# Start-up of a raw-semaphore attention and expert-routing kernel: split first row loads, split LayerNorm statistics, TensorE warm-up, reordered SP and GpSimd start

A Trainium2 kernel in raw Bass, reviewed for correctness before it was run.

## The reference

~~~python
import numpy as np
import jax
import jax.numpy as jnp
def _softmax(x, axis=-1):
    return jax.nn.softmax(x, axis=axis)
def _gelu(x):
    return jax.nn.gelu(x, approximate=True)
def _silu(x):
    return jax.nn.silu(x)
def _sigmoid(x):
    return jax.nn.sigmoid(x)
def _layernorm(x, axis=-1, eps=1e-05):
    m = jnp.mean(x, axis=axis, keepdims=True)
    v = jnp.var(x, axis=axis, keepdims=True)
    return (x - m) / jnp.sqrt(v + eps)
def _scatter_add(tgt, idx, src, axis=0):
    return tgt.at[idx].add(src)
def _segment_sum(src, seg, n):
    return jax.ops.segment_sum(src, seg, n)
kernel_name = 'mk_seq_preln_d1_jaxref_r8_4bca52'
def setup_inputs(seed: int=0):
    np.random.seed(seed)
    _w = jnp.asarray
    def _L0_attn_setup():
        import jax, jax.numpy as jnp
        import numpy as np
        ROPE_BASE = 10000.0
        def _rope_tables(T, head_dim, dtype):
            inv_freq = 1.0 / ROPE_BASE ** (jnp.arange(0, head_dim, 2, dtype=jnp.float32) / head_dim)
            freqs = jnp.arange(T, dtype=jnp.float32)[:, None] * inv_freq[None, :]
            freqs = jnp.repeat(freqs, 2, axis=-1)
            return (jnp.cos(freqs).astype(dtype), jnp.sin(freqs).astype(dtype))
        def _rotate_half(x):
            x = x.reshape(x.shape[:-1] + (-1, 2))
            x1, x2 = (x[..., 0], x[..., 1])
            return jnp.stack((-x2, x1), axis=-1).reshape(x.shape[:-2] + (-1,))
        def _apply_rope(x, cos, sin):
            return x * cos[None, None] + _rotate_half(x) * sin[None, None]
        key = jax.random.key(seed)
        k1, k2, k3 = jax.random.split(key, 3)
        B, T, C = (4, 256, 128)
        x = jax.random.normal(k1, (B, T, C), dtype=jnp.float32)
        W_attn = jax.random.normal(k2, (C, 3 * C), dtype=jnp.float32) * 0.02
        W_proj = jax.random.normal(k3, (C, C), dtype=jnp.float32) * 0.02
        return {'x': x, 'W_attn': W_attn, 'W_proj': W_proj}
    _L0_attn_in = _L0_attn_setup()
    def _L0_ffn_setup():
        import jax, jax.numpy as jnp
        import numpy as np
        from jax.scipy.special import logsumexp
        EPS = 1e-06
        SINKHORN_ITERS = 8
        TEMPERATURE = 1.0
        def sinkhorn(logits):
            t = jnp.log(jnp.clip(logits, EPS)) / TEMPERATURE
            for _ in range(SINKHORN_ITERS):
                t = t - logsumexp(t, axis=-2, keepdims=True)
                t = t - logsumexp(t, axis=-1, keepdims=True)
            return jnp.exp(t)
        key = jax.random.key(seed)
        k1, k2, k3 = jax.random.split(key, 3)
        b, n, d, e, h = (4, 512, 128, 8, 1)
        x = jax.random.normal(k1, (b, n, d), dtype=jnp.float32)
        gate_w = jax.random.normal(k2, (h, d, e), dtype=jnp.float32)
        experts = jax.random.normal(k3, (e, d, d), dtype=jnp.float32) * 0.02
        return {'x': x, 'gate_w': gate_w, 'experts': experts}
    _L0_ffn_in = _L0_ffn_setup()
    _d = {'L0_attn_x': _L0_attn_in['x'], 'L0_attn_W_attn': _L0_attn_in['W_attn'], 'L0_attn_W_proj': _L0_attn_in['W_proj'], 'L0_ffn_gate_w': _L0_ffn_in['gate_w'], 'L0_ffn_experts': _L0_ffn_in['experts']}
    _x0 = _d['L0_attn_x']
    _d['L0_attn_x'] = jax.random.normal(jax.random.fold_in(jax.random.key(seed), 1), (8, 512, 128), dtype=_x0.dtype)
    del _x0
    return _d
def reference(L0_attn_x, L0_attn_W_attn, L0_attn_W_proj, L0_ffn_gate_w, L0_ffn_experts):
    def _L0_attn_ref(x, W_attn, W_proj):
        import jax, jax.numpy as jnp
        import numpy as np
        ROPE_BASE = 10000.0
        def _rope_tables(T, head_dim, dtype):
            inv_freq = 1.0 / ROPE_BASE ** (jnp.arange(0, head_dim, 2, dtype=jnp.float32) / head_dim)
            freqs = jnp.arange(T, dtype=jnp.float32)[:, None] * inv_freq[None, :]
            freqs = jnp.repeat(freqs, 2, axis=-1)
            return (jnp.cos(freqs).astype(dtype), jnp.sin(freqs).astype(dtype))
        def _rotate_half(x):
            x = x.reshape(x.shape[:-1] + (-1, 2))
            x1, x2 = (x[..., 0], x[..., 1])
            return jnp.stack((-x2, x1), axis=-1).reshape(x.shape[:-2] + (-1,))
        def _apply_rope(x, cos, sin):
            return x * cos[None, None] + _rotate_half(x) * sin[None, None]
        B, T, C = x.shape
        n_head = 16
        hd = C // n_head
        qkv = x @ W_attn
        q, k, v = jnp.split(qkv, 3, axis=-1)
        q = q.reshape(B, T, n_head, hd).transpose(0, 2, 1, 3)
        k = k.reshape(B, T, n_head, hd).transpose(0, 2, 1, 3)
        v = v.reshape(B, T, n_head, hd).transpose(0, 2, 1, 3)
        cos, sin = _rope_tables(T, hd, x.dtype)
        q = _apply_rope(q, cos, sin)
        k = _apply_rope(k, cos, sin)
        att = jnp.einsum('bhqd,bhkd->bhqk', q, k) * (1.0 / jnp.sqrt(jnp.array(hd, dtype=x.dtype)))
        causal = jnp.tril(jnp.ones((T, T), dtype=bool))
        att = jnp.where(causal[None, None], att, jnp.array(-jnp.inf, dtype=att.dtype))
        att = jax.nn.softmax(att, axis=-1)
        y = jnp.einsum('bhqk,bhkd->bhqd', att, v)
        y = y.transpose(0, 2, 1, 3).reshape(B, T, C)
        return y @ W_proj
    def _L0_ffn_ref(x, gate_w, experts):
        import jax, jax.numpy as jnp
        import numpy as np
        from jax.scipy.special import logsumexp
        EPS = 1e-06
        SINKHORN_ITERS = 8
        TEMPERATURE = 1.0
        def sinkhorn(logits):
            t = jnp.log(jnp.clip(logits, EPS)) / TEMPERATURE
            for _ in range(SINKHORN_ITERS):
                t = t - logsumexp(t, axis=-2, keepdims=True)
                t = t - logsumexp(t, axis=-1, keepdims=True)
            return jnp.exp(t)
        b, n, d = x.shape
        h, _, e = gate_w.shape
        m = n // e
        xh = x[:, None]
        gate_logits = jnp.einsum('bhnd,hde->bhne', xh, gate_w)
        gates = sinkhorn(gate_logits)
        g = jnp.swapaxes(gates, -1, -2)
        gv, idx = jax.lax.top_k(g, m)
        gate_values = jnp.swapaxes(gv, -1, -2)
        routed_indices = jnp.swapaxes(idx, -1, -2)
        hard_gates = (gate_values > 0.5).astype(x.dtype)
        bi = jnp.arange(b)[:, None, None, None]
        hi = jnp.arange(h)[None, :, None, None]
        routed = xh[bi, hi, routed_indices]
        experts4 = experts[:, None, :, :]
        out = jnp.einsum('bhmei,ehio->bhmeo', routed, experts4)
        out = out * hard_gates[..., None]
        y = jnp.zeros_like(xh).at[bi, hi, routed_indices].set(out)
        return y[:, 0]
    x = L0_attn_x
    x = x + _L0_attn_ref(_layernorm(x, axis=-1), L0_attn_W_attn, L0_attn_W_proj)
    x = x + _L0_ffn_ref(_layernorm(x, axis=-1), L0_ffn_gate_w, L0_ffn_experts)
    return x
_drawn_inputs = setup_inputs
def setup_inputs(seed=0):
    import zlib
    import numpy as np
    out = dict(_drawn_inputs(seed))
    spreads = {}
    factors = {'L0_attn_W_attn': 5.65, 'L0_attn_W_proj': 3.685}
    for name, (base, spread) in spreads.items():
        noise = np.random.default_rng([zlib.crc32(name.encode()), seed]).standard_normal(out[name].shape)
        drawn = base * np.exp(spread * noise) if base else spread * noise
        out[name] = jnp.asarray(drawn.astype(out[name].dtype))
    for name, factor in factors.items():
        out[name] = (out[name] * factor).astype(out[name].dtype)
    return out
~~~

## The kernel before

This version passed the check below.

Parts that the change does not touch are left out, as marked.

~~~python
import numpy as np
import concourse.bass as bass
from concourse import mybir
from contextlib import ExitStack
F32 = mybir.dt.float32
F16 = mybir.dt.float16
BF16 = mybir.dt.bfloat16
U32 = mybir.dt.uint32
ACT = mybir.ActivationFunctionType
ALU = mybir.AluOpType
AX = mybir.AxisListType
B, T, C = 8, 512, 128
H, HD = 16, 8
E = 8
P = 128
TB = T // P
PAIRS = H // 2
TOPK = T // E
SINKHORN_ITERS = 8
MID = B * E - 2
LN_EPS = 1e-5
CLIP_EPS = 1e-6
Q_PART = [0, 0, 0, 1, 1, 2]
K_PART = [1, 0, 2, 0, 1, 0]
SLOTS = [[slice(0, 3), slice(3, 5), slice(5, 6)], [slice(1, 6, 2), slice(0, 5, 4), slice(2, 3)]]
PRODUCTS = len(Q_PART)
HEAD_ROWS = len(Q_PART) * HD
ROWS_K = 2 * HEAD_ROWS
MAX_ROW = ROWS_K
ALL_K = MAX_ROW + 8
VS = HD + 1
VKB = H * VS + 32
STEP = [("w", 8), ("n", 0), ("n", 1), ("v", 0), ("u", 0), ("w", 9), ("x", 0), ("u", 1), ("u", 2),
        ("v", 3), ("u", 3), ("mx", 0), ("v", 1), ("v", 2), ("u", 4), ("c", 0), ("x", 1), ("u", 5),
        ("c", 1), ("u", 6), ("c", 2), ("x", 2), ("u", 7), ("c", 3), ("c", 4), ("c", 5), ("x", 3),
        ("ot", 0), ("c", 6), ("u", 8), ("c", 7), ("u", 9), ("x", 4)]
LAST_V = [i for kind, i in STEP if kind == "v"][-1]
EXTRAS = {(0, 1): "xnT n", (0, 2): "q n", (0, 3): "qs n", (0, 4): "k n", (1, 0): "ks n",
          (1, 1): "yT p", (1, 2): "proj p", (1, 3): "v n", (2, 4): "xn2T p", (3, 2): "logits p"}
ROTATE = {(0, "c", 4): 0, (1, "u", 2): 1}
CUT = {(1, "x", 0): (0, 0), (1, "v", 1): (1, 0), (1, "c", 1): (1, 1), (1, "u", 6): (0, 1),
       (1, "x", 3): (1, 2)}
CUT_V = {(1, "c", 4): (0, 2)}
PART_ORDER = [(0, 0), (1, 0), (1, 1), (0, 1), (1, 2), (0, 2)]
SUBTRACT = {(1, "u", 2): (1, 0), (1, "u", 3): (0, 0), (1, "c", 1): (0, 1), (1, "u", 6): (1, 1)}
NORMALIZE = (0, "w", 9)
# ... lines 47 to 49 left out
UNITS = [[(3, i, 0)] for i in range(4)] + [[(2, i, 0), (0, i, 3 * P)] for i in range(4)] + \
        [[(1, 2 * i, 0), (1, 2 * i + 1, 2 * P)] for i in range(2)]
NU = len(UNITS)
CHUNKS = [[(i, 0, 0)] for i in range(4)] + [[(i, 1, 0), (i, 3, 3 * P)] for i in range(4)] + \
         [[(2 * i, 2, 0), (2 * i + 1, 2, 2 * P)] for i in range(2)]
NC = len(CHUNKS)
AT = {(i, kb): (c, col) for c, parts in enumerate(CHUNKS) for i, kb, col in parts}
BANK = [0, 1, 2, 0, 1, 2, 0, 1, 2, 1]
BACK = [4, 2, 4, 3, 3, 3, 3, 3, 3, 2]
NZ = 8
ZEROED = {0: 2, 1: 6, 3: 6, 2: 8}
# ... lines 61 to 71 left out
MISC = _shared_bank_order()
MISC_START = ["xnT n"]
MISC_END = ["ot3 p", "yT p", "proj p", "xn2T p", "logits p"]
PREV = sum(m.endswith("p") for m in MISC)
NEXT = sum(m.endswith("n") for m in MISC)
DIRECT = 5
STORED = DIRECT * TB
SHARE = [[3], [3], [3], [2, 3], [2, 3]]
OTHERS = [[t for t in range(TB) if t not in own] for own in SHARE]
DENSE_END, DENSE_SINK = 3, SINKHORN_ITERS
# ... lines 82 to 101 left out
def build(nc, x_in, w_qkv, w_swap, w_proj, gate_w, experts, rope, tri, ident, small, out):
    ctx = ExitStack()
    with ctx:
        def sb(name, shape, dt=F32):
            return ctx.enter_context(nc.sbuf_tensor(name, shape, dt))
        def sem(name):
            return ctx.enter_context(nc.semaphore(name))
        YS = sb("YS", [P, 22 * E * C])
# ... lines 110 to 119 left out
        KZ = [[arena([P, PAIRS, T], BF16) for h in range(2)] for i in range(2)]
        QP = [arena([P, PAIRS, T], BF16) for i in range(2)]
        PT = [arena([P, NC, T]) for i in range(2)]
        assert STORED * E * C <= taken[0] <= 22 * E * C
        WQKV = sb("WQKV", [P, 3 * C])
        WSWAP = sb("WSWAP", [P, 2 * C])
        WPROJ = sb("WPROJ", [P, C])
        WGATE = sb("WGATE", [P, E])
        WEXP = sb("WEXP", [P, E, C])
        ROPE = sb("ROPE", [P, 4, T])
        TRI = sb("TRI", [P, T])
        IDF = sb("IDF", [P, P])
        IDB = sb("IDB", [P, P], BF16)
        SMALL = sb("SMALL", [P, T + 2 * B * E - 2 + E])
        RANKC = sb("RANKC", [P, 2 * B * E - 2], BF16)
        ONES = sb("ONES", [P, P])
        NHALF = sb("NHALF", [P, B * TB])
        ONER = sb("ONER", [2, PAIRS // 2, T], BF16)
        X = sb("X", [P, B * TB, C])
        LG = sb("LG", [P, B * TB, E])
        VP = [sb(f"VP{i}", [P, TB * VKB]) for i in range(2)]
        XN = sb("XN", [P, TB, C])
        XNT = sb("XNT", [P, T])
        ST = sb("ST", [P, B * TB, 6])
        MV = sb("MV", [P, B * TB, 2])
        RSTD = sb("RSTD", [P, B * TB])
        SHIFT = sb("SHIFT", [P, B * TB])
        TC = sb("TC", [P, T])
        TS = sb("TS", [P, T])
        RES = [sb(f"RES{w}", [P, T]) for w in range(2)]
        PARTS = [sb(f"PARTS{w}", [P, 3, T], BF16) for w in range(2)]
        MX = [sb(f"MX{i}", [P, 16]) for i in range(2)]
        NMX = sb("NMX", [P, 8, 2, 2], BF16)
        JUNK = [sb(f"JUNK{i}", [P, T], BF16) for i in range(3)]
        OT = sb("OT", [P, T])
        RSUM = sb("RSUM", [P, TB, 4])
        Y = sb("Y", [P, TB, C])
        YT = sb("YT", [P, T])
# ... lines 158 to 163 left out
        KT = sb("KT", [P, B, TB, E])
        PROD = sb("PROD", [P, 2, TB, B * E // 2])
        GATES = sb("GATES", [P, TB, B, E])
        SCALED = sb("SCALED", [P, B, TB, E])
        RINV = sb("RINV", [P, B * TB])
        RSC = sb("RSC", [P, B * TB])
        CSUM = sb("CSUM", [P, B, E])
        CSC = sb("CSC", [P, B, E])
        GT = [sb(f"GT{i}", [B * E, T]) for i in range(2)]
        TOPV = [sb(f"TOPV{i}", [B * E, 8]) for i in range(2)]
        TOPI = sb("TOPI", [B * E, TOPK], U32)
        TOPF = sb("TOPF", [B * E, 2, TOPK])
        IT = sb("IT", [P, B * E // 2])
        TOKEN = sb("TOKEN", [P, T], F16)
        OH = [sb(f"OH{i}", [P, T], BF16) for i in range(4)]
        RT = sb("RT", [B * E, T])
        KEY = sb("KEY", [P, TB * B, E])
        KMAX = sb("KMAX", [P, B * TB])
        HARD = sb("HARD", [P, B * TB, E])
        OPEN = sb("OPEN", [P, TB * B, E])
        W = sb("W", [P, TB * B * E])
        XS = [sb(f"XS{i}", [P, T]) for i in range(2)]
        WY = [YS[:, E * C * n:E * C * n + E * C].rearrange("p (e c) -> p e c", e=E)
# ... lines 187 to 190 left out
        CHB = ctx.enter_context(nc.psum_tensor("CHB", [P, 3 * T], F32))
        ROWB = ctx.enter_context(nc.psum_tensor("ROWB", [P, 3 * T], F32))
        CH = [CHB[:, T * i:T * i + T] for i in range(3)]
        ROWP = [ROWB[:, T * i:T * i + T] for i in range(3)]
        PVB = ctx.enter_context(nc.psum_tensor("PVB", [P, T], F32))
        MB = ctx.enter_context(nc.psum_tensor("MB", [P, T], F32))
        MBH = MB[:, :].bitcast(BF16)
        MB4 = MB[:, :].rearrange("p (a c) -> p a c", a=TB)
        SUMS = (MB, PVB)
        FIRSTB = ROWP + CH[0:2]
        EXPB = [CHB[:, 0:2 * T], ROWB[:, 0:2 * T]]
        DIRECTB = [(CH[0], CH[1]), (ROWP[0], ROWP[1]), (CH[2], PVB[:, :]), (ROWP[2], MB[:, :])]
        xn2_dram = nc.dram_tensor("xn2_scratch", [B, P, T], F32, kind="Internal").ap()
        scratch = nc.dram_tensor("parts_scratch", [2, 2, PRODUCTS, HD, 2, PAIRS, T], BF16, kind="Internal").ap()
        ident_loaded = sem("ident_loaded")
        x_first = sem("x_first_loaded")
        x_rest = sem("x_rest_loaded")
        weights = sem("weights_loaded")
        tables = sem("tables_loaded")
        later_weights = sem("later_weights_loaded")
        first_full = sem("first_projections")
        built = sem("constants_built")
        first_turned = sem("first_turned")
        one_rows = sem("one_rows_loaded")
        rows_ready = sem("score_rows_ready")
        row_max = sem("row_max_done")
# ... lines 217 to 224 left out
        misc_free = sem("misc_free")
        ln_stats = sem("ln_stats")
        ln_rstd = sem("ln_rstd")
        xn_ready = sem("xn_ready")
        ln2_stats = sem("ln2_stats")
        ln2_rstd = sem("ln2_rstd")
        xn2_ready = sem("xn2_ready")
        resid = [sem("q_residual"), sem("k_residual")]
        part = [sem("q_part"), sem("k_part")]
        xn2_saved = sem("xn2_saved")
        stored = [sem("q_stored"), sem("k_stored")]
        loaded = [sem("q_loaded"), sem("k_loaded")]
        sink_prod = [sem(f"sinkhorn_product_{h}") for h in range(2)]
        sink_sum = [sem(f"sinkhorn_sum_{h}") for h in range(2)]
        sink_step = [sem(f"sinkhorn_step_{h}") for h in range(2)]
        gt_ready = sem("gates_transposed")
        top_found = sem("top_eight_found")
        top_placed = sem("top_eight_placed")
        top_removed = sem("top_eight_removed")
        topi_ready = sem("top_indices")
        it_ready = sem("indices_transposed")
# ... lines 246 to 263 left out
        def batches(eng, one):
# ... lines 265 to 268 left out
            one(Batch(B - 1, 1, nxt=False))
        def store_part(queue, b, par, w, n):
            queue.wait_ge(part[w], 3 * b + n + 1)
            dst = scratch[w, par][SLOTS[w][n]].rearrange("s d h a t -> (d h a) s t")
            queue.dma_start(dst, PARTS[w][:, n:n + 1, :].to_broadcast([P, dst.shape[1], T])).then_inc(stored[w], 16)
        def load_rows(queue, b, par, w):
            queue.wait_ge(stored[w], 48 * b + 48)
            for h in range(2):
                rows = (QP[par] if w == 0 else KZ[par][h])[:, :, :].rearrange("p a t -> p (a t)")
                queue.dma_start(rows[HEAD_ROWS * h:HEAD_ROWS * h + HEAD_ROWS, :],
                                scratch[w, par, :, :, h].rearrange("s d a t -> (s d) (a t)")).then_inc(loaded[w], 16)
        @block.sync
        def _(sp):
            xv = x_in.rearrange("b (t p) c -> b p t c", p=P)
            Xv = [X[:, TB * b:TB * b + TB, :] for b in range(B)]
            sp.dma_start(Xv[0], xv[0]).then_inc(x_first, 16)
            sp.dma_start(IDF[:, :], ident).then_inc(ident_loaded, 16)
            sp.dma_start(WQKV[:, :], w_qkv).then_inc(weights, 16)
            sp.dma_start(WSWAP[:, :], w_swap).then_inc(weights, 16)
            sp.dma_start(ROPE[:, :, :], rope).then_inc(weights, 16)
            sp.dma_start(TRI[:, :], tri).then_inc(tables, 16)
            sp.dma_start(SMALL[:, :], small).then_inc(tables, 16)
            sp.dma_start(WPROJ[:, :], w_proj).then_inc(later_weights, 16)
            sp.dma_start(WGATE[:, :], gate_w).then_inc(later_weights, 16)
            for b in range(1, B):
                sp.dma_start(Xv[b], xv[b]).then_inc(x_rest, 16)
            sp.dma_start(WEXP[:, :, :], experts.rearrange("e d o -> d e o")).then_inc(later_weights, 16)
            sp.wait_ge(built, 8)
            for i in range(2):
                for h in range(2):
                    for j in range(2):
                        r = MAX_ROW + 4 * j + 2 * h
                        sp.dma_start(KZ[i][h][r:r + 2, j:PAIRS:2, :], ONER[:, :, :]).then_inc(one_rows, 16)
            for n in range(3):
                store_part(sp, 0, 0, 0, n)
            load_rows(sp, 0, 0, 0)
            def one(bt):
                if bt.nxt:
                    for w, n in PART_ORDER:
                        store_part(sp, bt.b + 1, 1 - bt.par, w, n)
                    if bt.prev:
                        sp.wait_ge(chunk_ready, 4 * NC * bt.b)
                    load_rows(sp, bt.b + 1, 1 - bt.par, 0)
                    load_rows(sp, bt.b + 1, 1 - bt.par, 1)
                if bt.prev:
                    save_xn2(bt)
# ... lines 315 to 330 left out
            for b in list(range(DIRECT, B)) + list(range(DIRECT)):
                if b >= DIRECT:
                    sp.wait_ge(chain, TB * E * (b - DIRECT + 1))
                else:
                    own, others = by_now(b)
                    own = min(own + own % 2, by_now(DIRECT - 1)[0])
# ... lines 337 to 340 left out
        @block.tensor
        def _(pe):
            def misc(bt, name):
                n = bt.misc(name)
                if not isinstance(n, int) or n > 0:
                    pe.wait_ge(misc_free, n)
            def score_rows(b, par, s, u):
                n = 4 * NU * b + NU * s + u
                if s == 0 and u == 0:
                    pe.wait_ge(loaded[0], 32 * b + 32)
                    pe.wait_ge(loaded[1], 32 * b + 32)
                if not isinstance(b, int) or n >= BACK[u]:
                    pe.wait_ge(row_max, n + 1 - BACK[u])
                for qb, i, col in UNITS[u]:
                    pair, keys = 2 * s + i // 2, P * (qb + 1)
                    last = pe.matmul(ROWP[BANK[u]][:, col:col + keys], QP[par][0:ROWS_K, pair, P * qb:keys],
                                     KZ[par][i % 2][0:ROWS_K, pair, 0:keys], start=True, stop=True)
                last.then_inc(rows_ready, 1)
            def chunk(b, par, s, c, bt):
                n = 4 * NC * b + NC * s + c
                if c == 0:
                    pe.wait_ge(misc_free, bt.misc(f"mx{s}") + 1)
                if not isinstance(b, int) or n >= BACK[c]:
                    pe.wait_ge(exp_done, n + 1 - BACK[c])
                for i, kb, col in CHUNKS[c]:
                    pair, n = 2 * s + i // 2, T - P * kb
                    last = pe.matmul(CH[BANK[c]][:, col:col + n], KZ[par][i % 2][0:ALL_K, pair, P * kb:P * kb + P],
                                     QP[par][0:ALL_K, pair, P * kb:T], start=True, stop=True)
                last.then_inc(chunk_ready, 1)
            def values(b, par, s, kb):
                pe.wait_ge(causal_done, NZ * (4 * b + s) + ZEROED[kb])
                if kb == 0 and not (isinstance(b, int) and 4 * b + s == 0):
                    pe.wait_ge(pv_copied, 4 * b + s)
                for i in range(4):
                    c, col = AT[i, kb]
                    v = VKB * kb + VS * (4 * s + i)
                    last = pe.matmul(PVB[32 * i:32 * i + 32, P * kb:T], VP[par][:, v:v + 32],
                                     PT[s % 2][:, c, col:col + T - P * kb],
                                     start=(kb == 0), stop=(kb == LAST_V))
# ... lines 380 to 396 left out
            def xn_transposed(bt):
                misc(bt, "xnT")
                pe.wait_ge(xn_ready, bt.b + 2)
                transposes(lambda t: XN[:, t, :]).then_inc(misc_full, 1)
            def project(bt, name, weight):
# ... lines 402 to 416 left out
                transposes(lambda t: Y[:, t, :]).then_inc(misc_full, 1)
            def proj(bt): by_tiles(bt, "proj", YT, WPROJ[:, :], C)
            def xn2_transposed(bt):
                misc(bt, "xn2T")
                pe.wait_ge(xn2_ready, bt.b)
                transposes(lambda t: XN2[:, t, :]).then_inc(misc_full, 1)
            def logits(bt): by_tiles(bt, "logits", XN2S, WGATE[:, :], E)
            extras = {"xnT": xn_transposed, "q": q, "qs": qs, "k": k, "ks": ks, "v": v,
                      "yT": y_transposed, "proj": proj, "xn2T": xn2_transposed, "logits": logits}
            pe.wait_ge(ident_loaded, 16)
            start = Batch(-1, 1, order=MISC_START)
            xn_transposed(start)
            pe.wait_ge(weights, 48)
            pe.wait_ge(misc_free, 1)
            for w, bank in zip((WQKV[:, 0:C], WSWAP[:, 0:C], WQKV[:, C:2 * C], WSWAP[:, C:2 * C]), FIRSTB):
                pe.matmul(bank, w, XNT[:, :], start=True, stop=True).then_inc(first_full, 1)
            for t in range(TB):
                last = pe.matmul(FIRSTB[4][:, C * t:C * t + C], XNT[:, P * t:P * t + P], WQKV[:, 2 * C:3 * C],
                                 start=True, stop=True)
            last.then_inc(first_full, 1)
            pe.wait_ge(later_weights, 48)
            pe.wait_ge(built, 8)
            for u in range(NU):
                score_rows(0, 0, 0, u)
            pe.wait_ge(one_rows, 128)
            def one(bt):
                b, par = bt.b, bt.par
                for s in range(4):
                    nb, npar, ns = (b, par, s + 1) if s < 3 else (b + 1, 1 - par, 0)
                    vb, vpar, vs = (b, par, s - 1) if s > 0 else (b - 1, 1 - par, 3)
                    has_next, has_values = s < 3 or bt.nxt, s > 0 or bt.prev
                    for kind, i in STEP:
                        if kind == "u" and has_next:
                            score_rows(nb, npar, ns, i)
                        elif kind == "mx":
                            max_rows(bt, b, s)
                        elif kind == "c":
                            chunk(b, par, s, i, bt)
                        elif kind == "w" and has_values:
                            chunk(vb, vpar, vs, i, bt)
                        elif kind == "v" and has_values:
                            values(vb, vpar, vs, i)
                        elif kind == "ot" and has_values:
                            out_transposed(bt, vb, vs, f"ot{vs}")
                        elif kind == "x" and bt.extra(s, i):
                            extras[bt.extra(s, i)](bt)
            batches(pe, one)
# ... lines 464 to 515 left out
            pe.transpose(MB[:, 0:B * E], TOPF[:, :, :].rearrange("p a j -> p (a j)"),
                         IDF[0:B * E, 0:B * E]).then_inc(it_ready, 1)
            pe.sem_inc(onehot_used, 4)
            for j in range(B * E // 2):
# ... lines 520 to 528 left out
        def _(act):
            def take(bt, name, dst, src):
                act.wait_ge(misc_full, bt.misc(name) + 1)
                act.activation(dst, src, ACT.Copy).then_inc(misc_free, 1)
            def xn_taken(bt): take(bt, "xnT", XNT[:, :], MB[:, :])
            def v_taken(bt):
                dst = VP[1 - bt.par][:, :].rearrange("p (t v) -> p t v", t=TB)[:, :, 0:H * VS]
                act.wait_ge(misc_full, bt.misc("v") + 1)
                spread_v(dst, MB4).then_inc(misc_free, 1)
            def spread_v(dst, src):
# ... lines 539 to 542 left out
            def normalize_x(b):
                for t in range(TB):
                    tile = bass.ds(TB * b + t, 1)
                    last = act.activation(XN[:, t, :], X[:, tile, :].rearrange("p a c -> p (a c)"), ACT.Identity,
                                          scale=RSTD[:, tile], bias=SHIFT[:, tile])
                last.then_inc(xn_ready, 1)
            def normalize_x2(b):
                act.wait_ge(ln2_rstd, b + 1)
                for t in range(TB):
                    last = act.activation(XN2[:, t, :], X[:, bass.ds(TB * b + t, 1), :].rearrange("p a c -> p (a c)"),
# ... lines 553 to 555 left out
            def xn2_taken(bt):
                if not isinstance(bt.b, int) or bt.b > 1:
                    act.wait_ge(xn2_saved, 16 * bt.b - 16)
                take(bt, "xn2T", XN2S[:, :], MB[:, :])
            def cut(b, w, i):
                act.wait_ge(resid[w], 3 * b + i + 1)
                if i == 0 and not (isinstance(b, int) and b == 0):
                    act.wait_ge(stored[w], 48 * b)
                act.activation(PARTS[w][:, i, :], RES[w][:, :], ACT.Copy).then_inc(part[w], 1)
            def exps(b, s, c):
                act.wait_ge(chunk_ready, 4 * NC * b + NC * s + c + 1)
                if c == 0 and not (isinstance(b, int) and 4 * b + s < 2):
                    act.wait_ge(pv_done, 4 * b + s - 1)
                act.activation(PT[s % 2][:, c, :], CH[BANK[c]], ACT.Exp).then_inc(exp_done, 1)
            def max_rows_taken(bt, par, s):
                take(bt, f"mx{s}", QP[par][MAX_ROW:ALL_K, 2 * s:2 * s + 2, :],
                     MBH[MAX_ROW:ALL_K, 0:T].unsqueeze(1).to_broadcast([ALL_K - MAX_ROW, 2, T]))
            def values_taken(b, s):
                act.wait_ge(pv_done, 4 * b + s + 1)
                act.activation(OT[:, :], PVB[:, :], ACT.Copy).then_inc(pv_copied, 1)
            extras = {"xnT": xn_taken, "v": v_taken, "yT": y_taken, "xn2T": xn2_taken}
            start = Batch(-1, 1, order=MISC_START)
            xn_taken(start)
            act.wait_ge(built, 8)
            act.wait_ge(first_full, 5)
            spread_v(VP[0][:, :].rearrange("p (t v) -> p t v", t=TB)[:, :, 0:H * VS],
                     FIRSTB[4].rearrange("p (a c) -> p a c", a=TB))
            for n in range(3):
                store_part(act, 0, 0, 1, n)
            load_rows(act, 0, 0, 1)
            def one(bt):
                for s in range(4):
                    vb, vs = (bt.b, s - 1) if s > 0 else (bt.b - 1, 3)
                    for kind, i in STEP:
                        if kind == "c":
                            exps(bt.b, s, i)
                        elif kind == "w" and (s > 0 or bt.prev):
                            exps(vb, vs, i)
                        elif kind == "mx":
                            max_rows_taken(bt, bt.par, s)
                        elif (kind, i) == ("v", LAST_V) and (s > 0 or bt.prev):
                            values_taken(vb, vs)
                        elif kind == "x" and bt.extra(s, i) in extras:
                            extras[bt.extra(s, i)](bt)
                        if bt.nxt and (s, kind, i) in CUT:
                            cut(bt.b + 1, *CUT[s, kind, i])
                        if bt.nxt and (s, kind, i) == NORMALIZE:
                            normalize_x(bt.b + 1)
                        if bt.prev and (s, kind, i) == NORMALIZE2:
                            normalize_x2(bt.b - 1)
            act.wait_ge(ln_rstd, 2)
            batches(act, one)
            end = Batch(B, 0, order=MISC_END)
            def copy_outputs(n):
                act.wait_ge(y_full, n + 1)
                act.activation(YS[:, E * C * n:E * C * n + E * C], EXPB[n % 2], ACT.Copy).then_inc(y_copied, 1)
            exps(B - 1, 3, 8)
            exps(B - 1, 3, 9)
# ... lines 614 to 619 left out
            for n in range(2, STORED):
                copy_outputs(n)
            act.wait_ge(w_ready, 1)
            order = [(b, t) for b in range(DIRECT) for t in OTHERS[b]]
            for j, (b, t) in enumerate(order):
                if j >= 2:
                    act.wait_ge(folded, 4 * (j - 2) + 1)
                for e in range(E):
                    last = act.activation(WY[j % 2][:, e, :], outputs(TB * b + t, e), ACT.Copy, scale=weight(b, t, e))
                last.then_inc(weighted, 1)
        @block.gpsimd
        def _(pool):
            pool.memset(NHALF[:, :], -0.5)
            pool.memset(ONES[:, :], 1.0).then_inc(built, 1)
            def rstd(n, stats, mv, dst, shift, done):
                pool.wait_ge(stats, n)
                pool.nop(nofuse=True)
                pool.tensor_scalar(dst, mv[:, :, 1], LN_EPS, None, ALU.add)
                pool.tensor_scalar(shift, mv[:, :, 0], -1.0, None, ALU.mult)
                pool.drain()
                pool.tensor_tensor(dst, dst, NHALF[:, 0:dst.shape[1]], ALU.pow)
                pool.drain()
                pool.tensor_tensor(shift, shift, dst, ALU.mult).then_inc(done, 1)
            def rotate(bt, w):
                b = bt.b + 1
                pool.wait_ge(misc_free, bt.misc(("qs", "ks")[w]) + 1)
                if not (isinstance(b, int) and b == 0):
                    pool.wait_ge(part[w], 3 * b)
                pool.tensor_tensor(RES[w][:, :], TC[:, :], TS[:, :], ALU.add).then_inc(resid[w], 1)
            def subtract(b, w, i):
                pool.wait_ge(part[w], 3 * b + i + 1)
                pool.tensor_tensor(RES[w][:, :], RES[w][:, :], PARTS[w][:, i, :], ALU.subtract).then_inc(resid[w], 1)
            def causal(b, s, z):
                c = z + 2 if z >= 2 else 2 * z + 1
                pool.wait_ge(exp_done, 4 * NC * b + NC * s + c + 1)
                pool.nop(nofuse=True)
                if z < 2:
                    v = PT[s % 2][:, c - 1:c + 1, 0:P]
                else:
                    cols = [col // P for _, _, col in CHUNKS[c]]
                    v = PT[s % 2][:, c, :].rearrange("p (a t) -> p a t", a=TB)[:, 0:TB:cols[1] - cols[0], :]
                pool.affine_select(out=v, in_=v, pattern=[[0, 2], [1, P]], compare_op=ALU.is_ge, fill=0.0,
                                   base=0, channel_multiplier=-1).then_inc(causal_done, 1)
            rstd(1, ln_stats, MV[:, 0:TB], RSTD[:, 0:TB], SHIFT[:, 0:TB], ln_rstd)
            pool.memset(ONER[:, :, :], 1.0).then_inc(built, 1)
            for i in range(2):
                pool.memset(KZ[i][1][:, :, :].rearrange("p a t -> p (a t)").bitcast(U32), 0).then_inc(built, 1)
            rstd(2, ln_stats, MV[:, TB:], RSTD[:, TB:], SHIFT[:, TB:], ln_rstd)
            def one(bt):
                for s in range(4):
                    for kind, i in STEP:
                        vb, vs = (bt.b, s - 1) if s > 0 else (bt.b - 1, 3)
                        if kind == "c" and (i >= 4 or i % 2 == 1):
                            causal(bt.b, s, i - 2 if i >= 4 else i // 2)
                        if kind == "w" and (s > 0 or bt.prev):
                            causal(vb, vs, i - 2)
                        if bt.nxt and (s, kind, i) in ROTATE:
                            rotate(bt, ROTATE[s, kind, i])
                        if bt.nxt and (s, kind, i) in SUBTRACT:
                            subtract(bt.b + 1, *SUBTRACT[s, kind, i])
                        if bt.prev and (s, kind, i) == RSTD2_AT:
                            rstd(bt.b, ln2_stats, MV2, RSTD2[:, :], SHIFT2[:, :], ln2_rstd)
            batches(pool, one)
            causal(B - 1, 3, 6)
            causal(B - 1, 3, 7)
            rstd(B, ln2_stats, MV2, RSTD2[:, :], SHIFT2[:, :], ln2_rstd)
            order = [(b, t) for b in range(DIRECT) for t in OTHERS[b]]
            for j, (b, t) in enumerate(order):
                x = X[:, TB * b + t, :]
                pool.wait_ge(weighted, j + 1)
                pool.tensor_tensor(SUM4[:, :, :], WY[j % 2][:, 0:4, :], WY[j % 2][:, 4:8, :], ALU.add).then_inc(folded, 1)
                pool.wait_ge(folded, 4 * j + 1)
                pool.tensor_tensor(SUM2[:, :, :], SUM4[:, 0:2, :], SUM4[:, 2:4, :], ALU.add).then_inc(folded, 1)
                pool.wait_ge(folded, 4 * j + 2)
                pool.tensor_tensor(SUM1[:, :], SUM2[:, 0, :], SUM2[:, 1, :], ALU.add).then_inc(folded, 1)
                pool.wait_ge(folded, 4 * j + 3)
                pool.tensor_tensor(x, SUM1[:, :], x, ALU.add).then_inc(folded, 1)
        @block.vector
        def _(dve):
            dve.memset(KZ[0][0][:, :, :].rearrange("p a t -> p (a t)").bitcast(U32), 0).then_inc(built, 1)
            dve.memset(KZ[1][0][:, :, :].rearrange("p a t -> p (a t)").bitcast(U32), 0).then_inc(built, 1)
            def tile_of(b, t):
                return X[:, bass.ds(4 * b + t, 1), :].rearrange("p a c -> p (a c)")
            def statistics(tiles, st, mv, done):
                for t, x in enumerate(tiles):
                    dve.bn_stats(out=st[:, t, :], in_=x)
# ... lines 706 to 709 left out
            def cut(b, w, i):
                dve.wait_ge(resid[w], 3 * b + i + 1)
                if i == 0:
                    dve.wait_ge(stored[w], 48 * b)
                dve.tensor_copy(PARTS[w][:, i, :], RES[w][:, :]).then_inc(part[w], 1)
            def turn(bt, name, i, w, dst):
# ... lines 716 to 754 left out
            def statistics2(bt):
                b = bt.b - 1
                dve.wait_ge(misc_free, bt.misc("proj") + 1)
                dve.nop(nofuse=True)
                statistics([tile_of(b, t) for t in range(TB)], ST2, MV2, ln2_stats)
            def clip_logits(bt):
                dve.wait_ge(misc_full, bt.misc("logits") + 1)
# ... lines 762 to 766 left out
            dve.wait_ge(x_first, 16)
            statistics([X[:, t, :] for t in range(TB)], ST[:, 0:TB], MV[:, 0:TB], ln_stats)
            dve.wait_ge(ln_rstd, 1)
            for t in range(TB):
                last = dve.tensor_scalar(XN[:, t, :], X[:, t, :], MV[:, t, 0:1], RSTD[:, t:t + 1], ALU.subtract, ALU.mult)
            last.then_inc(xn_ready, 1)
            for i in range(2):
                dve.memset(VP[i][:, :], 1.0).then_inc(built, 1)
            dve.wait_ge(ident_loaded, 16)
            dve.tensor_copy(IDB[:, :], IDF[:, :])
            dve.wait_ge(weights, 48)
            def first_turn(i):
                dve.wait_ge(first_full, i + 1)
                if i == 2:
                    dve.wait_ge(resid[0], 1)
                last = dve.tensor_tensor((TC, TS)[i % 2][:, :], FIRSTB[i], ROPE[:, i, :], ALU.mult)
                if i % 2 == 1:
                    last.then_inc(first_turned, 1)
            def first_sum(w):
                dve.wait_ge(first_turned, w + 1)
# ... lines 787 to 803 left out
            first_sum(1)
            first_cut(1, 0)
            first_subtract(1, 0)
            first_cut(1, 1)
            first_subtract(1, 1)
            first_cut(1, 2)
            dve.wait_ge(tables, 32)
            dve.tensor_copy(RANKC[:, :], SMALL[:, T:T + 2 * B * E - 2])
            dve.tensor_copy(TOKEN[:, :], SMALL[:, 0:T])
            dve.wait_ge(x_rest, 16 * (B - 1))
            statistics([X[:, t, :] for t in range(TB, B * TB)], ST[:, TB:], MV[:, TB:], ln_stats)
            for u in range(NU):
                row_maxima(0, 0, u)
            def one(bt):
                b, par = bt.b, bt.par
                for s in range(4):
                    nb, npar, ns = (b, par, s + 1) if s < 3 else (b + 1, 1 - par, 0)
                    has_next, has_values = s < 3 or bt.nxt, s > 0 or bt.prev
                    for kind, i in STEP:
                        if kind == "u" and has_next:
                            row_maxima(nb, ns, i)
                        elif kind == "n":
                            minus_max(b, s, i)
                        elif kind == "ot" and has_values:
                            out_taken(bt, (s - 1) % 4)
                        elif kind == "x" and bt.extra(s, i) in extras:
                            extras[bt.extra(s, i)](bt)
                        if bt.nxt and (s, kind, i) in CUT_V:
                            cut(bt.b + 1, *CUT_V[s, kind, i])
                        if bt.prev and (s, kind, i) == STATISTICS2:
                            statistics2(bt)
            batches(dve, one)
# ... lines 836 to 843 left out
            def halves(h):
                n = B // 2
                bs = slice(n * h, n * h + n)
                return (KT[:, bs, :, :], SCALED[:, bs, :, :],
                        PROD[:, h, :, :].rearrange("p t (b e) -> p b t e", b=n),
                        RINV[:, n * TB * h:n * TB * h + n * TB], RSC[:, n * TB * h:n * TB * h + n * TB], CSC[:, bs, :])
            def rows(v):
                return v.rearrange("p (b t) -> p b t", t=TB).unsqueeze(3).to_broadcast([P, B // 2, TB, E])
            lg4 = LG[:, :, :].rearrange("p (b t) e -> p b t e", b=B)
# ... lines 853 to 858 left out
            for h in range(2):
                kt, _, prod, _, rsc, _ = halves(h)
                dve.tensor_tensor(prod, kt, rows(rsc), ALU.mult).then_inc(sink_prod[h], 1)
            def rescale(i, h, steps, last=False):
                kt, scaled, prod, rinv, rsc, csc = halves(h)
# ... lines 864 to 903 left out
            ROUNDS = TOPK // 8
# ... lines 905 to 966 left out
_OUT = (B, T, C)
# ... lines 968 to 989 left out
def kernel(L0_attn_x, L0_attn_W_attn, L0_attn_W_proj, L0_ffn_gate_w, L0_ffn_experts):
# ... lines 991 to 1004 left out
    args = [nc.dram_tensor(f"in_{name}", a.shape, mybir.dt.from_np(a.dtype), kind="ExternalInput").ap()
            for name, a in arrays.items()]
    out = nc.dram_tensor("out_0", _OUT, F32, kind="ExternalOutput").ap()
# ... lines 1008 to 1011 left out
~~~

## The change

The change shortens the time before the first batch's scores begin. The first batch's query and key rows load in two pieces, pairs 0 and 1 under new semaphores and the rest under `loaded`, so the first score group starts sooner. LayerNorm statistics of batches 1 and 2 move into the wait for the weights. Spare transposes into `PVB` are meant to keep TensorE's clock up, and GpSimd's zero fills move out of the way of VectorE's first normalisation.

~~~diff
--- before.py
+++ after.py
@@ -27,8 +27,9 @@
 HEAD_ROWS = len(Q_PART) * HD
 ROWS_K = 2 * HEAD_ROWS
 MAX_ROW = ROWS_K
 ALL_K = MAX_ROW + 8
+EARLY = 2
 VS = HD + 1
 VKB = H * VS + 32
 STEP = [("w", 8), ("n", 0), ("n", 1), ("v", 0), ("u", 0), ("w", 9), ("x", 0), ("u", 1), ("u", 2),
         ("v", 3), ("u", 3), ("mx", 0), ("v", 1), ("v", 2), ("u", 4), ("c", 0), ("x", 1), ("u", 5),
@@ -203,8 +204,9 @@
         xn2_dram = nc.dram_tensor("xn2_scratch", [B, P, T], F32, kind="Internal").ap()
         scratch = nc.dram_tensor("parts_scratch", [2, 2, PRODUCTS, HD, 2, PAIRS, T], BF16, kind="Internal").ap()
         ident_loaded = sem("ident_loaded")
         x_first = sem("x_first_loaded")
+        x_second = sem("x_second_loaded")
         x_rest = sem("x_rest_loaded")
         weights = sem("weights_loaded")
         tables = sem("tables_loaded")
         later_weights = sem("later_weights_loaded")
@@ -232,8 +234,9 @@
         resid = [sem("q_residual"), sem("k_residual")]
         part = [sem("q_part"), sem("k_part")]
         xn2_saved = sem("xn2_saved")
         stored = [sem("q_stored"), sem("k_stored")]
+        first_loaded = [sem("q_first_loaded"), sem("k_first_loaded")]
         loaded = [sem("q_loaded"), sem("k_loaded")]
         sink_prod = [sem(f"sinkhorn_product_{h}") for h in range(2)]
         sink_sum = [sem(f"sinkhorn_sum_{h}") for h in range(2)]
         sink_step = [sem(f"sinkhorn_step_{h}") for h in range(2)]
@@ -276,8 +279,13 @@
             for h in range(2):
                 rows = (QP[par] if w == 0 else KZ[par][h])[:, :, :].rearrange("p a t -> p (a t)")
                 queue.dma_start(rows[HEAD_ROWS * h:HEAD_ROWS * h + HEAD_ROWS, :],
                                 scratch[w, par, :, :, h].rearrange("s d a t -> (s d) (a t)")).then_inc(loaded[w], 16)
+        def first_rows(queue, w, lo, hi):
+            for h in range(2):
+                rows = (QP[0] if w == 0 else KZ[0][h])[HEAD_ROWS * h:HEAD_ROWS * h + HEAD_ROWS, lo:hi, :]
+                queue.dma_start(rows, scratch[w, 0, :, :, h, lo:hi, :].rearrange("s d a t -> (s d) a t")
+                                ).then_inc((first_loaded if lo == 0 else loaded)[w], 16)
         @block.sync
         def _(sp):
             xv = x_in.rearrange("b (t p) c -> b p t c", p=P)
             Xv = [X[:, TB * b:TB * b + TB, :] for b in range(B)]
@@ -290,19 +298,22 @@
             sp.dma_start(SMALL[:, :], small).then_inc(tables, 16)
             sp.dma_start(WPROJ[:, :], w_proj).then_inc(later_weights, 16)
             sp.dma_start(WGATE[:, :], gate_w).then_inc(later_weights, 16)
             for b in range(1, B):
-                sp.dma_start(Xv[b], xv[b]).then_inc(x_rest, 16)
+                sp.dma_start(Xv[b], xv[b]).then_inc(x_second if b <= EARLY else x_rest, 16)
             sp.dma_start(WEXP[:, :, :], experts.rearrange("e d o -> d e o")).then_inc(later_weights, 16)
+            for n in range(3):
+                store_part(sp, 0, 0, 0, n)
+            sp.wait_ge(stored[0], 48)
+            first_rows(sp, 0, 0, 2)
+            sp.wait_ge(stored[1], 48)
+            first_rows(sp, 0, 2, PAIRS)
             sp.wait_ge(built, 8)
             for i in range(2):
                 for h in range(2):
                     for j in range(2):
                         r = MAX_ROW + 4 * j + 2 * h
                         sp.dma_start(KZ[i][h][r:r + 2, j:PAIRS:2, :], ONER[:, :, :]).then_inc(one_rows, 16)
-            for n in range(3):
-                store_part(sp, 0, 0, 0, n)
-            load_rows(sp, 0, 0, 0)
             def one(bt):
                 if bt.nxt:
                     for w, n in PART_ORDER:
                         store_part(sp, bt.b + 1, 1 - bt.par, w, n)
@@ -346,10 +357,14 @@
                     pe.wait_ge(misc_free, n)
             def score_rows(b, par, s, u):
                 n = 4 * NU * b + NU * s + u
                 if s == 0 and u == 0:
-                    pe.wait_ge(loaded[0], 32 * b + 32)
-                    pe.wait_ge(loaded[1], 32 * b + 32)
+                    first = isinstance(b, int) and b == 0
+                    pe.wait_ge(first_loaded[0] if first else loaded[0], 32 if first else 32 * b + 32)
+                    pe.wait_ge(first_loaded[1] if first else loaded[1], 32 if first else 32 * b + 32)
+                elif isinstance(b, int) and b == 0 and (s, u) == (1, 0):
+                    pe.wait_ge(loaded[0], 32)
+                    pe.wait_ge(loaded[1], 32)
                 if not isinstance(b, int) or n >= BACK[u]:
                     pe.wait_ge(row_max, n + 1 - BACK[u])
                 for qb, i, col in UNITS[u]:
                     pair, keys = 2 * s + i // 2, P * (qb + 1)
@@ -422,9 +437,13 @@
                 transposes(lambda t: XN2[:, t, :]).then_inc(misc_full, 1)
             def logits(bt): by_tiles(bt, "logits", XN2S, WGATE[:, :], E)
             extras = {"xnT": xn_transposed, "q": q, "qs": qs, "k": k, "ks": ks, "v": v,
                       "yT": y_transposed, "proj": proj, "xn2T": xn2_transposed, "logits": logits}
+            def warm_up(n):
+                for _ in range(n):
+                    pe.transpose(PVB[:, 0:P], IDF[:, :], IDF[:, :])
             pe.wait_ge(ident_loaded, 16)
+            warm_up(18)
             start = Batch(-1, 1, order=MISC_START)
             xn_transposed(start)
             pe.wait_ge(weights, 48)
             pe.wait_ge(misc_free, 1)
@@ -435,8 +454,10 @@
                                  start=True, stop=True)
             last.then_inc(first_full, 1)
             pe.wait_ge(later_weights, 48)
             pe.wait_ge(built, 8)
+            pe.wait_ge(stored[1], 48)
+            warm_up(16)
             for u in range(NU):
                 score_rows(0, 0, 0, u)
             pe.wait_ge(one_rows, 128)
             def one(bt):
@@ -581,9 +602,11 @@
             spread_v(VP[0][:, :].rearrange("p (t v) -> p t v", t=TB)[:, :, 0:H * VS],
                      FIRSTB[4].rearrange("p (a c) -> p a c", a=TB))
             for n in range(3):
                 store_part(act, 0, 0, 1, n)
-            load_rows(act, 0, 0, 1)
+            act.wait_ge(stored[1], 48)
+            first_rows(act, 1, 0, 2)
+            first_rows(act, 1, 2, PAIRS)
             def one(bt):
                 for s in range(4):
                     vb, vs = (bt.b, s - 1) if s > 0 else (bt.b - 1, 3)
                     for kind, i in STEP:
@@ -660,12 +683,13 @@
                     v = PT[s % 2][:, c, :].rearrange("p (a t) -> p a t", a=TB)[:, 0:TB:cols[1] - cols[0], :]
                 pool.affine_select(out=v, in_=v, pattern=[[0, 2], [1, P]], compare_op=ALU.is_ge, fill=0.0,
                                    base=0, channel_multiplier=-1).then_inc(causal_done, 1)
             rstd(1, ln_stats, MV[:, 0:TB], RSTD[:, 0:TB], SHIFT[:, 0:TB], ln_rstd)
+            pool.wait_ge(xn_ready, 1)
             pool.memset(ONER[:, :, :], 1.0).then_inc(built, 1)
             for i in range(2):
                 pool.memset(KZ[i][1][:, :, :].rearrange("p a t -> p (a t)").bitcast(U32), 0).then_inc(built, 1)
-            rstd(2, ln_stats, MV[:, TB:], RSTD[:, TB:], SHIFT[:, TB:], ln_rstd)
+            rstd(3, ln_stats, MV[:, TB:], RSTD[:, TB:], SHIFT[:, TB:], ln_rstd)
             def one(bt):
                 for s in range(4):
                     for kind, i in STEP:
                         vb, vs = (bt.b, s - 1) if s > 0 else (bt.b - 1, 3)
@@ -773,8 +797,11 @@
             for i in range(2):
                 dve.memset(VP[i][:, :], 1.0).then_inc(built, 1)
             dve.wait_ge(ident_loaded, 16)
             dve.tensor_copy(IDB[:, :], IDF[:, :])
+            early = TB * EARLY + TB
+            dve.wait_ge(x_second, 16 * EARLY)
+            statistics([X[:, t, :] for t in range(TB, early)], ST[:, TB:early], MV[:, TB:early], ln_stats)
             dve.wait_ge(weights, 48)
             def first_turn(i):
                 dve.wait_ge(first_full, i + 1)
                 if i == 2:
@@ -809,10 +836,10 @@
             first_cut(1, 2)
             dve.wait_ge(tables, 32)
             dve.tensor_copy(RANKC[:, :], SMALL[:, T:T + 2 * B * E - 2])
             dve.tensor_copy(TOKEN[:, :], SMALL[:, 0:T])
-            dve.wait_ge(x_rest, 16 * (B - 1))
-            statistics([X[:, t, :] for t in range(TB, B * TB)], ST[:, TB:], MV[:, TB:], ln_stats)
+            dve.wait_ge(x_rest, 16 * (B - 1 - EARLY))
+            statistics([X[:, t, :] for t in range(early, B * TB)], ST[:, early:], MV[:, early:], ln_stats)
             for u in range(NU):
                 row_maxima(0, 0, u)
             def one(bt):
                 b, par = bt.b, bt.par
~~~

## The check

The check is the build for the chip, then a run in the instruction-level simulator with its race detector on. The run must end, and the outputs must be finite and agree with the reference within bounds. The ways it can end:

A. it passes
B. a data race: two accesses to the same memory (SBUF, PSUM or DRAM) that nothing orders, a PSUM bank conflict among them
C. a semaphore race: a wait that different increments can meet, or an increment or clear that is not ordered with a wait and can change what the wait sees
D. deadlock or hang: instructions wait on each other for ever, whether the build finds the cycle, the simulator stops, or the run times out
E. NaN or inf turns up in an output or on the way
F. wrong values: finite, but they differ from the reference by more than the check allows
G. a read of memory that was never written or still holds another tile's data, or an access out of bounds
H. the build refuses the kernel: no space, an operand or instruction that the hardware rules do not allow, or a check of the builder such as low-precision accumulation
I. the chip stops the program with an error

## The review, before the run

**Split row loads (riskiest).**
- `first_rows` with `lo == 0` issues two DMAs per side, so `first_loaded[w]` reaches 32. The call with `lo == 2` issues two more, so `loaded[w]` still reaches 32 after batch 0. Later waits of `32 * b + 32` keep their values.
- Group `s` reads `pair = 2 * s + i // 2`. Group 0 touches only pairs 0 and 1, which are covered by `first_loaded >= 32` on both sides.
- Pairs 2 to 7 are first read by `score_rows(0, 0, 1, 0)`, which waits for `loaded >= 32`. `("u", 0)` is the first unit of its group in `STEP`, and `chunk` for group 1 comes later on the same engine.
- Batch 0 must be a Python int for the special branch. `values` and `exps` already rely on that.
- Batch 1's loads cannot satisfy the 32. They need `stored` 96, hence batch 1's projections, which PE issues at `("x", 2)` and later, after that wait.

**Writes beside reads.**
- The pair 2 to 7 DMAs may run while PE reads pairs 0 and 1: disjoint columns.
- `one_rows` and `max_rows_taken` write partitions 96 to 103, while the loads write 0 to 95.
- KZ zeroing precedes ACT's loads because ACT still executes `act.wait_ge(built, 8)`.
- SP now loads `QP[0]` before its own `built` wait. `QP` is never zeroed in the shown code, and SP's KZ writes stay behind that wait.

**Scratch and PARTS.**
- SP waits `stored[0] >= 48` before reading q, and ACT waits `stored[1] >= 48` before reading k.
- Batch 2's stores reuse parity 0 of `scratch`. They depend on projections issued after PE saw the loads complete.

**Projection banks.** `FIRSTB[0:3]` is `ROWP`, which `score_rows` overwrites. `first_loaded` implies `stored`, hence `part`, hence VectorE has read the q and k banks. `FIRSTB[4]` is `CH[1]`. It is next written by `chunk`, after ACT's `mx` copy, which follows `spread_v` on ACT.

**Shapes.** The source is `[6, 8, n, 512]` merged to `[48, n, 512]`. The s stride is eight d strides, so the merge is legal. The destination is `[48, n, 512]`, n = 2 or 6.

**Statistics.**
- `x_second` gets 2 × 16 = 32 and the wait is `16 * EARLY` = 32. `x_rest` gets 5 × 16 = 80 and the wait is 80.
- Tiles 4 to 11 and 12 to 31 cover the rest exactly, with matching `ST` and `MV` slices.
- The earlier waits of 1 and 2 show one `ln_stats` increment per call. There are now three calls, and `rstd(3, ...)` waits for all of them. `ln_rstd` still ends at 2.

**Warm-up.**
- `IDF` is loaded, and float32 transposes go to a float32 bank.
- No shown code reads `PVB` before `pv_done`, and no other engine touches it this early.
- The Trainium skill's PSUM page says a start matmul clears the written bits of its bank and quadrants. Each quadrant's first `values` matmul has `start=(kb == 0)` over columns 0 to T, so the leftovers vanish. PE writes land in issue order.

**Deadlock.**
- GpSimd's new `xn_ready >= 1` needs VectorE's first normalisation, which needs only `ln_rstd >= 1`, signalled earlier by GpSimd.
- `built` is 4 from GpSimd plus 4 from VectorE. VectorE's last share, the `VP` fills, comes before its `x_second` wait.
- SP's and PE's `stored[1] >= 48` needs ACT's stores, hence `first_cut(1, ...)` on VectorE, which needs `x_second` and `weights`, whose loads SP issues before its waits, and `first_full`. PE signals that before its wait.
- SP reaches `one_rows` without needing PE's score rows.

**Numerics.** The same operands are computed in the same order per tile.

**Least trust.** The branch in `score_rows` that replaces one wait by two deserves the least trust, followed by any unseen wait on `x_rest` with the old total of 112. None is visible, and X's readers are ordered through `ln_rstd`.

Chances: A 92%, B 3%, C 1%, D 1.5%, E 0.5%, F 0.5%, G 0.5%, H 0.9%, I 0.1%.

Forecast: A

## The result

The version passed the check. It also gave the right result on a Trainium2 chip.

## An earlier try

An earlier version of this change failed with a semaphore race:

~~~text
SemaphoreRace: PE (I-305) waits for semaphore $135 q_loaded >= 32, which can be met by SP (I-76) (incremented it to 16), SP (I-77) (incremented it to 32) and also by SP (I-77) (incremented it to 32), SP (I-79) (incremented it to 48): on hardware the wait may pass after either.
~~~

From that version to this one:

~~~diff
--- before.py
+++ after.py
@@ -229,18 +229,19 @@
         ln_rstd = sem("ln_rstd")
         xn_ready = sem("xn_ready")
         ln2_stats = sem("ln2_stats")
         ln2_rstd = sem("ln2_rstd")
         xn2_ready = sem("xn2_ready")
         resid = [sem("q_residual"), sem("k_residual")]
         part = [sem("q_part"), sem("k_part")]
         xn2_saved = sem("xn2_saved")
         stored = [sem("q_stored"), sem("k_stored")]
+        first_loaded = [sem("q_first_loaded"), sem("k_first_loaded")]
         loaded = [sem("q_loaded"), sem("k_loaded")]
         sink_prod = [sem(f"sinkhorn_product_{h}") for h in range(2)]
         sink_sum = [sem(f"sinkhorn_sum_{h}") for h in range(2)]
         sink_step = [sem(f"sinkhorn_step_{h}") for h in range(2)]
         gt_ready = sem("gates_transposed")
         top_found = sem("top_eight_found")
         top_placed = sem("top_eight_placed")
         top_removed = sem("top_eight_removed")
         topi_ready = sem("top_indices")
@@ -277,19 +278,19 @@
             queue.wait_ge(stored[w], 48 * b + 48)
             for h in range(2):
                 rows = (QP[par] if w == 0 else KZ[par][h])[:, :, :].rearrange("p a t -> p (a t)")
                 queue.dma_start(rows[HEAD_ROWS * h:HEAD_ROWS * h + HEAD_ROWS, :],
                                 scratch[w, par, :, :, h].rearrange("s d a t -> (s d) (a t)")).then_inc(loaded[w], 16)
         def first_rows(queue, w, lo, hi):
             for h in range(2):
                 rows = (QP[0] if w == 0 else KZ[0][h])[HEAD_ROWS * h:HEAD_ROWS * h + HEAD_ROWS, lo:hi, :]
                 queue.dma_start(rows, scratch[w, 0, :, :, h, lo:hi, :].rearrange("s d a t -> (s d) a t")
-                                ).then_inc(loaded[w], 16)
+                                ).then_inc((first_loaded if lo == 0 else loaded)[w], 16)
         @block.sync
         def _(sp):
             xv = x_in.rearrange("b (t p) c -> b p t c", p=P)
             Xv = [X[:, TB * b:TB * b + TB, :] for b in range(B)]
             sp.dma_start(Xv[0], xv[0]).then_inc(x_first, 16)
             sp.dma_start(IDF[:, :], ident).then_inc(ident_loaded, 16)
             sp.dma_start(WQKV[:, :], w_qkv).then_inc(weights, 16)
             sp.dma_start(WSWAP[:, :], w_swap).then_inc(weights, 16)
             sp.dma_start(ROPE[:, :, :], rope).then_inc(weights, 16)
@@ -352,23 +353,23 @@
         def _(pe):
             def misc(bt, name):
                 n = bt.misc(name)
                 if not isinstance(n, int) or n > 0:
                     pe.wait_ge(misc_free, n)
             def score_rows(b, par, s, u):
                 n = 4 * NU * b + NU * s + u
                 if s == 0 and u == 0:
                     first = isinstance(b, int) and b == 0
-                    pe.wait_ge(loaded[0], 32 if first else 32 * b + 64)
-                    pe.wait_ge(loaded[1], 32 if first else 32 * b + 64)
+                    pe.wait_ge(first_loaded[0] if first else loaded[0], 32 if first else 32 * b + 32)
+                    pe.wait_ge(first_loaded[1] if first else loaded[1], 32 if first else 32 * b + 32)
                 elif isinstance(b, int) and b == 0 and (s, u) == (1, 0):
-                    pe.wait_ge(loaded[0], 64)
-                    pe.wait_ge(loaded[1], 64)
+                    pe.wait_ge(loaded[0], 32)
+                    pe.wait_ge(loaded[1], 32)
                 if not isinstance(b, int) or n >= BACK[u]:
                     pe.wait_ge(row_max, n + 1 - BACK[u])
                 for qb, i, col in UNITS[u]:
                     pair, keys = 2 * s + i // 2, P * (qb + 1)
                     last = pe.matmul(ROWP[BANK[u]][:, col:col + keys], QP[par][0:ROWS_K, pair, P * qb:keys],
                                      KZ[par][i % 2][0:ROWS_K, pair, 0:keys], start=True, stop=True)
                 last.then_inc(rows_ready, 1)
             def chunk(b, par, s, c, bt):
                 n = 4 * NC * b + NC * s + c
~~~

## Which parts matter

Each of these was run through the same check:

- the change without its part at lines 294 to 351 (from `sp.dma_start(Xv[b], xv[b]).then_inc(x_rest, 16)`) of the kernel before: deadlocked ("DeadlockException: Deadlock detected! / simulate(): machine quiescent with 45 timeline(s) still parked — deadlock: /   core 0 I-2437: parked on SemWait { wait: SyncWait { sync_type: semaphore, id: 131, ant_name: Some("k_part"), wait_mode: sem_ge_imm, wait_value: Some(1), wait_reg: None }, receive_overhead_ns: 4 }")
- the change without its part at lines 667 to 814 (from `rstd(2, ln_stats, MV[:, TB:], RSTD[:, TB:], SHIFT[:, TB:], ln_rstd)`) of the kernel before: deadlocked ("DeadlockException: Deadlock detected! / simulate(): machine quiescent with 55 timeline(s) still parked — deadlock: /   core 0 I-2453: parked on SemWait { wait: SyncWait { sync_type: semaphore, id: 123, ant_name: Some("ln_rstd"), wait_mode: sem_ge_imm, wait_value: Some(2), wait_reg: None }, receive_overhead_ns: 8 }")

## Why

**Separate semaphores for the two pieces decide it.** In the earlier try all four loads of a side raised `loaded[w]`, and PE waited for 32 and then for 64. The detector reported that `q_loaded >= 32` can be met by SP's I-76 and I-77, and also by I-77 and I-79. On SP, `first_rows(sp, 0, 0, 2)` issues two loads, `sp.wait_ge(stored[1], 48)` follows, and then `first_rows(sp, 0, 2, PAIRS)` issues two more. I-76 and I-77 are most likely the first pair, and I-79 a load of the second.

SP's wait orders when loads are issued, not when they land. A load of the second piece could therefore make up the 32 while one of the first was still in flight. PE would then read rows of pairs 0 and 1 that had not arrived. The Trainium skill's page "DMA: Bandwidth & Descriptors" gives the reason: each DMA engine that a transfer uses posts its own increment when its data has landed, and two DMAs in flight on one semaphore can fill each other's count.

**The fix makes each wait equal a full count.** With `(first_loaded if lo == 0 else loaded)[w]`, exactly two loads raise `first_loaded[w]`, so 32 means both landed. Two more raise `loaded[w]` to 32 in batch 0, so later waits of `32 * b + 32` keep their values. Batch 1's loads cannot supply batch 0's 32. They depend on projections that PE issues after its wait at `(s, u) == (1, 0)`.

**The second wait covers pairs 2 to 7.** Group 0 reads `pair = 2 * s + i // 2`, which is 0 or 1. Group 1 is the first to read beyond, and its `("u", 0)` stands before its other units. Dropping that wait would leave the later rows unordered (not run).

**The split input loads must be changed on both sides.** Two runs show this.
- Without the SP and PE part, the input loads of batches 1 to 7 all raise `x_rest` and nothing raises `x_second`. In VectorE's code, `dve.wait_ge(x_second, 16 * EARLY)` stands before `first_turn` and `first_cut(1, 0)`. In ACT's code, `store_part(act, 0, 0, 1, n)` waits at n = 0 for `part[1] >= 1`. VectorE waits for 32 that never comes, and ACT waits for VectorE. The message's `k_part` wait of 1 fits this.
- Without the statistics part, `x_rest` gets 5 × 16 = 80. In VectorE's code the old wait for 16 × 7 = 112 stands before the second `statistics` call. GpSimd's `rstd(2, ...)` needs that call, and ACT's `act.wait_ge(ln_rstd, 2)` stands before `batches(act, one)`. VectorE never gets 112, GpSimd waits for VectorE, and ACT waits for GpSimd. The message's `ln_rstd` wait of 2 fits this.

With all parts present, 2 × 16 = 32 and 5 × 16 = 80 match the waits. `rstd(3, ...)` covers all three statistics calls.

**The warm-up leaves nothing behind.** `warm_up` writes `PVB` after `pe.wait_ge(ident_loaded, 16)`. The first `values` matmul of each 32-partition slice has `start=(kb == 0)` over all 512 columns. It therefore overwrites, and both writers are PE.

**The moved SP code keeps KZ safe.** SP's early loads write only `QP[0]`. Its `ONER` loads into KZ still follow `sp.wait_ge(built, 8)`. ACT's loads into KZ follow `act.wait_ge(built, 8)`.

**Not settled.** No run isolates the warm-ups, `pool.wait_ge(xn_ready, 1)` or the new SP order. No time is shown, so whether the start became shorter is open.

## On a chip

This version also gave the right result on a Trainium2 chip, but a matching run does not cover every order in which DMA increments can arrive. The skill's DMA page says the engines of one DMA finish independently, so the protection against that rests on the code's full-count waits. Whether the warm-up and the earlier loads save time is open, since no timing is shown.

## The review in hindsight

The forecast was right. The deciding step was the count per semaphore: "`first_rows` with `lo == 0` issues two DMAs per side, so `first_loaded[w]` reaches 32", followed by "`loaded[w]` still reaches 32 after batch 0". It then asked whether other increments could meet that 32, and closed this with the dependence of batch 1's loads on PE. That is the question the earlier try failed.

The sums 32 and 80 for `x_second` and `x_rest` are the places that the two left-out runs turned into deadlocks. The third statistics call matched by `rstd(3, ...)` and the order check for GpSimd and VectorE also hold.

One omission: the review did not say why two semaphores are needed. Its line that the later loads "may run while PE reads pairs 0 and 1: disjoint columns" settles the memory, but not what those loads would do to a shared count. Naming that would have explained the new semaphore.

## What to carry to other kernels

When one group of DMAs is split so that a consumer can start on the first piece, give each piece its own semaphore and wait for its full count. A partial count on a shared semaphore can be filled by the later piece, and issuing the pieces one after the other does not prevent it. When increments move to a new semaphore, recount every wait on the old and the new one: both left-out runs deadlocked because only one side had changed.
